# A change to a kernel

A Trainium2 kernel in Tile. Each change is traced through the code before it is run; then its result is given, and at the end why.

## The inputs

From the reference program:

~~~python
kernel_name = 'mk_adaln_ffn_d1_seqx_r2_f89b1b'
~~~

The reference program's inputs, by name, type and shape:

~~~text
x: float32 [8, 1024, 512]
cond_512: float32 [8, 256]
L0_cond_weight: float32 [512, 512]
L0_cond_bias: float32 [512]
L0_cond_affine_w: float32 [512, 256]
L0_cond_affine_b: float32 [512]
L0_ffn_router_w: float32 [64, 512]
L0_ffn_e_bias: float32 [64]
L0_ffn_gate_w: float32 [64, 512, 256]
L0_ffn_up_w: float32 [64, 512, 256]
L0_ffn_down_w: float32 [64, 256, 512]
L0_ffn_sh_gate_w: float32 [512, 1024]
L0_ffn_sh_up_w: float32 [512, 1024]
L0_ffn_sh_down_w: float32 [1024, 512]
~~~

## The kernel

This version passes the check below.

~~~python
from collections import deque
from contextlib import ExitStack
import concourse.bass as bass
import concourse.tile as tile
from concourse import mybir
from concourse._compat import with_exitstack
from concourse.masks import make_identity
F32 = mybir.dt.float32
F32R = mybir.dt.float32r
BF16 = mybir.dt.bfloat16
I32 = mybir.dt.int32
AF = mybir.ActivationFunctionType
ALU = mybir.AluOpType
AX = mybir.AxisListType
SYNC = mybir.DependencyInfo(mybir.DependencyClass.Sync, mybir.DependencyReason.DATA)
P = 128
C = 512
NB8 = 8
TOK = 8192
NG = 16
E = 64
H = 256
HS = 1024
CAP = TOK
SLOTS = 4
T_ALL = 576
T_STATIC = 528
BLOCK = 8
AHEAD = 3
@with_exitstack
def kernel_body(
    ctx: ExitStack,
    tc: tile.TileContext,
    x: bass.AP,
    cond_w: bass.AP,
    weight: bass.AP,
    bias: bass.AP,
    affine_w: bass.AP,
    affine_b: bass.AP,
    router_w: bass.AP,
    e_bias: bass.AP,
    gate_w: bass.AP,
    up_w: bass.AP,
    down_w: bass.AP,
    sh_gate_w: bass.AP,
    sh_up_w: bass.AP,
    sh_down_w: bass.AP,
    out: bass.AP,
):
    nc = tc.nc
    xf = x.rearrange("b l c -> (b l) c")
    EN = mybir.EngineType
    ordered = ExitStack()
    ordered.enter_context(tc.manual_schedule(engines={EN.PE, EN.Activation, EN.DVE, EN.SP}))
    dram = ctx.enter_context(tc.tile_pool(name="dram", bufs=1, space=bass.MemoryType.DRAM))
    wd = dram.tile([E, P, 6144], F32, name="wd")
    yd = dram.tile([TOK + P, C], F32, name="yd")
    tab = dram.tile([E * CAP + P, 2], I32, name="tab")
    const = ctx.enter_context(tc.tile_pool(name="const", bufs=1))
    psum = ctx.enter_context(tc.tile_pool(name="psum", bufs=1, space=bass.MemoryType.PSUM))
    def ps_gu(name):
        return psum.tile([P, 512], F32, tag="gu", bufs=2, name=name)
    def ps_dn(name):
        return psum.tile([P, 512], F32, tag="dn", bufs=4, name=name)
    def ps_tr(name):
        return psum.tile([P, 512], F32, tag="tr", bufs=1, name=name)
    def ps_rt(name):
        return psum.tile([P, 512], F32, tag="rt", bufs=1, name=name)
    idf = const.tile([P, P], F32, name="idf")
    make_identity(nc, idf)
    ones_bf = const.tile([P, P], BF16, name="ones_bf")
    nc.gpsimd.memset(ones_bf, 1.0)
    tri_bf = const.tile([P, P], BF16, name="tri_bf")
    nc.gpsimd.affine_select(
        tri_bf, ones_bf, pattern=[[1, P]], compare_op=ALU.is_gt, fill=0.0, base=0, channel_multiplier=-1
    )
    jmask = const.tile([P, 8, 8], F32, name="jmask")
    nc.gpsimd.memset(jmask, 0.0)
    for j in range(1, 8):
        nc.gpsimd.memset(jmask[:, j, 0:j], 1.0)
    base = const.tile([P, E], F32, name="base")
    base0 = const.tile([P, E], F32, name="base0")
    ebias = const.tile([P, E], F32, name="ebias")
    vals = const.tile([P, NG * 32, 2], I32, name="vals")
    posi = const.tile([P, NG * 32], I32, name="posi")
    low = const.tile([E, E], F32, name="low")
    onesf = const.tile([E, E], F32, name="onesf")
    nc.gpsimd.memset(onesf, 1.0)
    nc.gpsimd.affine_select(
        low, onesf, pattern=[[-1, E]], compare_op=ALU.is_gt, fill=0.0, base=0, channel_multiplier=1
    )
    eid64 = const.tile([E, 1], F32, name="eid64")
    nc.gpsimd.iota(eid64, pattern=[[0, 1]], base=-64 * 64, channel_multiplier=64, allow_small_or_imprecise_dtypes=True)
    wsp = ctx.enter_context(ExitStack())
    rpool = wsp.enter_context(tc.tile_pool(name="rpool", bufs=1))
    wpool = wsp.enter_context(tc.tile_pool(name="wpool", bufs=1))
    shp = wsp.enter_context(tc.tile_pool(name="shp", bufs=1))
    apool = wsp.enter_context(tc.tile_pool(name="apool", bufs=1))
    shw = {}
    def sh_load(j):
        gu = shp.tile([P, 2, 2, 512], F32R, name=f"shgu_{j}")
        for k, w_ in ((0, sh_gate_w), (1, sh_up_w)):
            rg = wpool.tile([P, 512], F32, tag="raw", bufs=3, name=f"shrg_{j}_{k}")
            nc.sync.dma_start(
                rg.rearrange("p (c f) -> p c f", c=4), w_[:, j * P : j * P + P].rearrange("(c p) f -> p c f", p=P)
            )
            nc.scalar.copy(gu[:, k, 0], rg)
            nc.vector.tensor_tensor(gu[:, k, 1], rg, gu[:, k, 0].bitcast(F32), ALU.subtract)
        rd = wpool.tile([P, 512], F32, tag="raw", bufs=3, name=f"shrd_{j}")
        nc.sync.dma_start(rd, sh_down_w[j * P : j * P + P, :])
        dn = shp.tile([P, 2, 512], F32R, name=f"shdn_{j}")
        nc.scalar.copy(dn[:, 0], rd)
        nc.vector.tensor_tensor(dn[:, 1], rd, dn[:, 0].bitcast(F32), ALU.subtract)
        shw[j] = (gu, dn)
    wth = apool.tile([P, 4, C], F32R, name="wth")
    wtl = apool.tile([P, 4, C], F32R, name="wtl")
    st = apool.tile([P, 4, NB8], F32, name="st")
    dt_ = apool.tile([P, 4, NB8], F32, name="dt_")
    bia = apool.tile([P, 4], F32, name="bia")
    rwt = apool.tile([P, 4, E], F32, name="rwt")
    xr = {}
    def x_load(g):
        xr[g] = []
        for t in range(4):
            v = apool.tile([P, C], F32, tag="xy", bufs=4, name=f"xr_{g}_{t}")
            r = g * 512 + t * P
            nc.sync.dma_start(v, xf[r : r + P, :])
            xr[g].append(v)
    aw = []
    for q in range(2):
        a_ = apool.tile([P, 2, 256], F32, tag="io", bufs=4, name=f"aw_{q}")
        nc.sync.dma_start(a_, affine_w[q * 256 : q * 256 + 256, :].rearrange("(q p) d -> p q d", p=P))
        aw.append(a_)
    cw = apool.tile([NB8, 256], F32, tag="sg", name="cw")
    nc.sync.dma_start(cw, cond_w)
    ab = apool.tile([P, 4], F32, name="ab")
    nc.sync.dma_start(ab, affine_b.rearrange("(q p) -> p q", p=P))
    wr = []
    for q in range(4):
        a_ = apool.tile([P, C], F32, tag="yh", bufs=4, name=f"wr_{q}")
        nc.sync.dma_start(a_, weight[q * P : q * P + P, :])
        wr.append(a_)
    x_load(0)
    nc.sync.dma_start(bia, bias.rearrange("(q p) -> p q", p=P))
    rw = apool.tile([E, C], F32, tag="y1", name="rw")
    nc.sync.dma_start(rw, router_w)
    nc.sync.dma_start(ebias, e_bias.rearrange("(o e) -> o e", o=1).to_broadcast((P, E)))
    awt = [apool.tile([P, C], F32, tag="io", bufs=4, name=f"awt_{d}") for d in range(2)]
    cwt = apool.tile([P, 2, NB8], F32, name="cwt")
    for d in range(2):
        pt = ps_gu(f"pawt_{d}")
        for q in range(4):
            nc.tensor.transpose(pt[:, q * P : q * P + P], aw[q // 2][:, q % 2, d * P : d * P + P], idf)
        nc.scalar.copy(awt[d], pt)
        pc = ps_rt(f"pcwt_{d}")
        nc.tensor.transpose(pc[:, :NB8], cw[:, d * P : d * P + P], idf[:NB8, :NB8])
        nc.vector.tensor_copy(cwt[:, d, :], pc[:, :NB8])
    pst = ps_rt("pst")
    for q in range(4):
        for d in range(2):
            nc.tensor.matmul(
                pst[:, q * NB8 : q * NB8 + NB8], awt[d][:, q * P : q * P + P], cwt[:, d, :], start=d == 0, stop=d == 1
            )
    for q in range(4):
        nc.vector.tensor_scalar(
            st[:, q, :], pst[:, q * NB8 : q * NB8 + NB8], 1.0 / 16.0, ab[:, q : q + 1], ALU.mult, ALU.add
        )
    s2 = apool.tile([P, 4, NB8], F32, name="s2")
    nc.vector.tensor_tensor(s2, st, st, ALU.mult)
    wt2 = [apool.tile([P, C], F32, tag="yl", bufs=4, name=f"wt2_{cc}") for cc in range(4)]
    for cc in range(4):
        pt = ps_dn(f"pwt_{cc}")
        for q in range(4):
            nc.tensor.transpose(pt[:, q * P : q * P + P], wr[q][:, cc * P : cc * P + P], idf)
        nc.scalar.copy(wth[:, cc, :], pt)
        nc.vector.tensor_tensor(wtl[:, cc, :], pt, wth[:, cc, :].bitcast(F32), ALU.subtract)
        nc.scalar.activation(wt2[cc], pt, AF.Square)
    xh = [None] * 4
    xl = [None] * 4
    def xt(g, cc):
        b = g // 2
        pt = ps_tr(f"xt_{g}_{cc}")
        for t in range(4):
            nc.tensor.transpose(pt[:, t * P : t * P + P], xr[g][t][:, cc * P : cc * P + P], idf)
        h_ = apool.tile([P, 512], F32R, tag="xh", bufs=4, name=f"xh_{g}_{cc}")
        l_ = apool.tile([P, 512], F32R, tag="xl", bufs=4, name=f"xl_{g}_{cc}")
        s = st[:, cc, b : b + 1]
        nc.scalar.activation(h_, pt, AF.Copy, scale=s)
        nc.vector.scalar_tensor_tensor(l_, pt, s, h_.bitcast(F32), ALU.mult, ALU.subtract)
        xh[cc], xl[cc] = h_, l_
    for cc in range(4):
        xt(0, cc)
    pd = ps_rt("pd")
    for q in range(4):
        for cc in range(4):
            nc.tensor.matmul(
                pd[:, q * NB8 : q * NB8 + NB8], wt2[cc][:, q * P : q * P + P], s2[:, cc, :], start=cc == 0, stop=cc == 3
            )
    dv = apool.tile([P, 32], F32, name="dv")
    nc.vector.tensor_scalar(dv, pd[:, :32], 1e-8, None, ALU.add)
    dq = apool.tile([P, 32], F32, name="dq")
    nc.scalar.activation(dq, dv, AF.Sqrt)
    d0 = apool.tile([P, 32], F32, name="d0")
    nc.vector.reciprocal(d0, dq)
    d1 = apool.tile([P, 32], F32, name="d1")
    nc.vector.tensor_tensor(d1, d0, d0, ALU.mult)
    nc.vector.tensor_tensor(d1, d1, dv, ALU.mult)
    nc.vector.tensor_scalar(d1, d1, -0.5, 1.5, ALU.mult, ALU.add)
    nc.vector.tensor_tensor(dt_.rearrange("p q b -> p (q b)"), d0, d1, ALU.mult)
    pr = ps_rt("pr")
    for cc in range(4):
        nc.tensor.transpose(pr[:, cc * E : cc * E + E], rw[:, cc * P : cc * P + P], idf[:E, :E])
    nc.vector.tensor_copy(rwt.rearrange("p c e -> p (c e)"), pr[:, : 4 * E])
    unit_raw = {}
    def unit_load(u):
        e, k = divmod(u, 6)
        raw = wpool.tile([P, 512], F32, tag="raw", bufs=3, name=f"raw_{u}")
        if k < 4:
            nc.sync.dma_start(raw[:, 0:H], gate_w[e, k * P : k * P + P, :])
            nc.sync.dma_start(raw[:, H : 2 * H], up_w[e, k * P : k * P + P, :])
        else:
            nc.sync.dma_start(raw, down_w[e, (k - 4) * P : (k - 4) * P + P, :])
        unit_raw[u] = raw
    def unit_split(u):
        raw = unit_raw.pop(u)
        sp_ = wpool.tile([P, 2, 512], F32R, tag="split", bufs=3, name=f"split_{u}")
        nc.scalar.copy(sp_[:, 0, :], raw)
        nc.vector.tensor_tensor(sp_[:, 1, :], raw, sp_[:, 0, :].bitcast(F32), ALU.subtract)
        return sp_
    n_units = 6 * E
    ustate = {"load": 0, "split": 0, "store": None, "acc": 0.0}
    def unit_step():
        if ustate["split"] >= n_units and ustate["store"] is None:
            return
        if ustate["store"] is not None:
            u, sp_ = ustate["store"]
            e, k = divmod(u, 6)
            nc.sync.dma_start(wd[e, :, k * 1024 : k * 1024 + 1024], sp_.rearrange("p b f -> p (b f)").bitcast(F32))
            ustate["store"] = None
        if ustate["split"] < ustate["load"]:
            u = ustate["split"]
            ustate["store"] = (u, unit_split(u))
            ustate["split"] += 1
        while ustate["load"] < min(n_units, ustate["split"] + 3):
            unit_load(ustate["load"])
            ustate["load"] += 1
    routing = deque()
    rate = [0.0]
    def advance():
        if routing:
            try:
                next(routing[0])
            except StopIteration:
                routing.popleft()
    def fill(n=1):
        for _ in range(n):
            advance()
        ustate["acc"] += rate[0]
        while ustate["acc"] >= 1.0:
            ustate["acc"] -= 1.0
            unit_step()
    scatters = []
    def route(g, lg):
        sc = rpool.tile([P, 256], F32, tag="sc", name=f"sc_{g}")
        nc.scalar.activation(sc, lg[:, :256], AF.Sigmoid)
        sb = rpool.tile([P, 256], F32, tag="r1", name=f"sb_{g}")
        nc.vector.tensor_tensor(
            sb.rearrange("p (t e) -> p t e", t=4),
            sc.rearrange("p (t e) -> p t e", t=4),
            ebias.unsqueeze(1).to_broadcast((P, 4, E)),
            ALU.add,
        )
        yield
        v = sb.rearrange("p (g i) -> p g i", i=8)
        h1 = rpool.tile([P, 32, 4], F32, tag="r2", name=f"h1_{g}")
        l1 = rpool.tile([P, 32, 4], F32, tag="r3", name=f"l1_{g}")
        nc.vector.tensor_tensor(h1, v[:, :, 0:4], v[:, :, 4:8], ALU.max)
        nc.vector.tensor_tensor(l1, v[:, :, 0:4], v[:, :, 4:8], ALU.min)
        h2 = rpool.tile([P, 32, 2], F32, tag="h2", name=f"h2_{g}")
        m2 = rpool.tile([P, 32, 2], F32, tag="m2", name=f"m2_{g}")
        l2 = rpool.tile([P, 32, 2], F32, tag="l2", name=f"l2_{g}")
        nc.vector.tensor_tensor(h2, h1[:, :, 0:2], h1[:, :, 2:4], ALU.max)
        nc.vector.tensor_tensor(m2, h1[:, :, 0:2], h1[:, :, 2:4], ALU.min)
        nc.vector.tensor_tensor(l2, l1[:, :, 0:2], l1[:, :, 2:4], ALU.max)
        nc.vector.tensor_tensor(l2, l2, m2, ALU.max)
        yield
        h3 = rpool.tile([P, 32, 1], F32, tag="h3", name=f"h3_{g}")
        m3 = rpool.tile([P, 32, 1], F32, tag="m3", name=f"m3_{g}")
        l3 = rpool.tile([P, 32, 1], F32, tag="l3", name=f"l3_{g}")
        nc.vector.tensor_tensor(h3, h2[:, :, 0:1], h2[:, :, 1:2], ALU.max)
        nc.vector.tensor_tensor(m3, h2[:, :, 0:1], h2[:, :, 1:2], ALU.min)
        nc.vector.tensor_tensor(l3, l2[:, :, 0:1], l2[:, :, 1:2], ALU.max)
        nc.vector.tensor_tensor(l3, l3, m3, ALU.max)
        gs = rpool.tile([P, 4, 8], F32, tag="gs", name=f"gs_{g}")
        nc.vector.tensor_tensor(gs.rearrange("p t i -> p (t i)"), h3.rearrange("p g o -> p (g o)"), l3.rearrange("p g o -> p (g o)"), ALU.add)
        yield
        gi = gs.unsqueeze(2).to_broadcast((P, 4, 8, 8))
        gj = gs.unsqueeze(3).to_broadcast((P, 4, 8, 8))
        gt = rpool.tile([P, 4, 8, 8], F32, tag="r2", name=f"gt_{g}")
        ge = rpool.tile([P, 4, 8, 8], F32, tag="r3", name=f"ge_{g}")
        nc.vector.tensor_tensor(gt, gi, gj, ALU.is_gt)
        nc.vector.tensor_tensor(ge, gi, gj, ALU.is_ge)
        yield
        nc.vector.tensor_tensor(
            ge.rearrange("p t j i -> p t (j i)"),
            ge.rearrange("p t j i -> p t (j i)"),
            jmask.rearrange("p j i -> p (j i)").unsqueeze(1).to_broadcast((P, 4, 64)),
            ALU.mult,
        )
        nc.vector.tensor_tensor(
            gt.rearrange("p t j i -> p (t j i)"), gt.rearrange("p t j i -> p (t j i)"), ge.rearrange("p t j i -> p (t j i)"), ALU.max
        )
        yield
        cnt = rpool.tile([P, 32], F32, tag="cnt", name=f"cnt_{g}")
        nc.vector.tensor_reduce(cnt, gt.rearrange("p t j i -> p (t j) i"), AX.X, ALU.add)
        pen = rpool.tile([P, 32], F32, tag="pen", name=f"pen_{g}")
        nc.vector.tensor_scalar(pen, cnt, 3.5, -1.0e30, ALU.is_gt, ALU.mult)
        msk = rpool.tile([P, 256], F32, tag="r3", name=f"msk_{g}")
        nc.vector.tensor_tensor(
            msk.rearrange("p (g i) -> p g i", i=8), v, pen.unsqueeze(2).to_broadcast((P, 32, 8)), ALU.add
        )
        yield
        mx = rpool.tile([P, 32], F32, tag="mx", name=f"mx_{g}")
        mr = rpool.tile([P, 256], F32, tag="r2", name=f"mr_{g}")
        for t in range(4):
            nc.vector.max(mx[:, t * 8 : t * 8 + 8], msk[:, t * E : t * E + E])
            if t == 1:
                yield
        for t in range(4):
            nc.vector.match_replace(mr[:, t * E : t * E + E], mx[:, t * 8 : t * 8 + 8], msk[:, t * E : t * E + E], -3.0e38)
            if t % 2 == 1:
                yield
        sel = rpool.tile([P, 256], BF16, tag="sel", name=f"sel_{g}")
        nc.vector.tensor_tensor(sel, mr, msk, ALU.is_lt)
        yield
        yield
        rk = ps_rt(f"rk_{g}")
        for t in range(4):
            for s in range(t + 1):
                nc.tensor.matmul(
                    rk[:, t * E : t * E + E],
                    tri_bf if s == t else ones_bf,
                    sel[:, s * E : s * E + E],
                    start=s == 0,
                    stop=s == t,
                )
        for s in range(4):
            nc.tensor.matmul(rk[:, 256 : 256 + E], ones_bf, sel[:, s * E : s * E + E], start=s == 0, stop=s == 3)
        yield
        pos = rpool.tile([P, 256], F32, tag="r1", name=f"pos_{g}")
        nc.vector.tensor_tensor(
            pos.rearrange("p (t e) -> p t e", t=4),
            rk[:, :256].rearrange("p (t e) -> p t e", t=4),
            base.unsqueeze(1).to_broadcast((P, 4, E)),
            ALU.add,
        )
        nc.vector.tensor_tensor(base, rk[:, 256 : 256 + E], base, ALU.add)
        nc.vector.tensor_tensor(pos, pos, sel, ALU.mult)
        yield
        p8 = rpool.tile([P, 32], F32, tag="p8", name=f"p8_{g}")
        for t in range(4):
            nc.vector.max(p8[:, t * 8 : t * 8 + 8], pos[:, t * E : t * E + E])
            if t == 1:
                yield
        nc.vector.tensor_scalar(posi[:, g * 32 : g * 32 + 32], p8, -1.0, None, ALU.add)
        w8 = rpool.tile([P, 32], F32, tag="w8", name=f"w8_{g}")
        jk = rpool.tile([P, E], F32, tag="jk", name=f"jk_{g}")
        for t in range(4):
            for k in range(8):
                i = t * 8 + k
                nc.vector.scalar_tensor_tensor(
                    jk, pos[:, t * E : t * E + E], p8[:, i : i + 1], sc[:, t * E : t * E + E], ALU.is_equal, ALU.mult, accum_out=w8[:, i : i + 1]
                )
                if k % 4 == 3:
                    yield
        den = rpool.tile([P, 4], F32, tag="den", name=f"den_{g}")
        nc.vector.tensor_reduce(den, w8.rearrange("p (t k) -> p t k", t=4), AX.X, ALU.add)
        nc.vector.tensor_scalar(den, den, 1e-20, None, ALU.add)
        nc.vector.reciprocal(den, den)
        nc.vector.tensor_tensor(
            vals[:, g * 32 : g * 32 + 32, 1].bitcast(F32).rearrange("p (t k) -> p t k", t=4),
            w8.rearrange("p (t k) -> p t k", t=4),
            den.unsqueeze(2).to_broadcast((P, 4, 8)),
            ALU.mult,
        )
        for i in range(g * 32, g * 32 + 32):
            d = nc.gpsimd.indirect_dma_start(
                tab[:, :], bass.IndirectOffsetOnAxis(ap=posi[:, i : i + 1], axis=0), vals[:, i, :], None
            )
            if scatters:
                tc.declare_no_dep(d.ins, group="tab", reason="every position is written once")
            tc.add_to_no_dep_group("tab", d.ins)
            scatters.append(d.ins)
    def cond(g):
        yts, yhs, yls = [], [], []
        b = g // 2
        for oc in range(4):
            p_ = ps_gu(f"cond_{g}_{oc}")
            n = 0
            for a_, b_ in ((wth, xh), (wtl, xh), (wth, xl)):
                for cc in range(4):
                    nc.tensor.matmul(p_, a_[:, cc, oc * P : oc * P + P], b_[cc], start=n == 0, stop=n == 11)
                    n += 1
            y1 = apool.tile([P, 512], F32, tag="y1", name=f"y1_{g}_{oc}")
            nc.scalar.activation(y1, p_, AF.Identity, bias=bia[:, oc : oc + 1], scale=dt_[:, oc, b : b + 1])
            yt = apool.tile([P, 512], F32, tag="xy", bufs=4, name=f"yt_{g}_{oc}")
            nc.vector.tensor_scalar(yt, y1, 256.0, -256.0, ALU.min, ALU.max)
            yh = apool.tile([P, 512], F32R, tag="yh", bufs=4, name=f"yh_{g}_{oc}")
            yl = apool.tile([P, 512], F32R, tag="yl", bufs=4, name=f"yl_{g}_{oc}")
            nc.scalar.copy(yh, yt)
            nc.vector.tensor_tensor(yl, yt, yh.bitcast(F32), ALU.subtract)
            yts.append(yt)
            yhs.append(yh)
            yls.append(yl)
            fill()
        return yts, yhs, yls
    def rows(g, t, yts, lg):
        pt = ps_tr(f"yr_{g}_{t}")
        for oc in range(4):
            nc.tensor.transpose(pt[:, oc * P : oc * P + P], yts[oc][:, t * P : t * P + P], idf)
        for oc in range(4):
            nc.tensor.matmul(
                lg[:, t * E : t * E + E], yts[oc][:, t * P : t * P + P], rwt[:, oc, :], start=oc == 0, stop=oc == 3
            )
        yr = apool.tile([P, 512], F32, tag="io", bufs=4, name=f"yr_{g}_{t}")
        nc.scalar.copy(yr, pt)
        r = g * 512 + t * P
        nc.sync.dma_start(yd[r : r + P, :], yr)
    def gu_half(g, j, half, yh, yl):
        gu = shw[j][0]
        p_ = ps_gu(f"gu_{g}_{j}_{half}")
        n = 0
        for b_, m_ in ((0, yh), (1, yh), (0, yl)):
            for cc in range(4):
                nc.tensor.matmul(p_, gu[:, half, b_, cc * P : cc * P + P], m_[cc], start=n == 0, stop=n == 11)
                n += 1
        return p_
    def hidden(g, j, pg, pu):
        sg = apool.tile([P, 512], F32, tag="sg", name=f"sg_{g}_{j}")
        nc.scalar.activation(sg, pg, AF.Silu)
        nc.vector.tensor_tensor(sg, sg, pu, ALU.mult)
        hh = apool.tile([P, 512], F32R, tag="hh", bufs=2, name=f"hh_{g}_{j}")
        hl = apool.tile([P, 512], F32R, tag="hl", bufs=2, name=f"hl_{g}_{j}")
        nc.scalar.copy(hh, sg)
        nc.vector.tensor_tensor(hl, sg, hh.bitcast(F32), ALU.subtract)
        return hh, hl
    def sh_down(j, pd_, hh, hl):
        dn = shw[j][1]
        for t in range(4):
            for n, (a_, b_) in enumerate(((hh, 0), (hh, 1), (hl, 0))):
                nc.tensor.matmul(
                    pd_[t], a_[:, t * P : t * P + P], dn[:, b_, :], start=j == 0 and n == 0, stop=j == 7 and n == 2
                )
    def shared_out(g, pd_):
        for t in range(4):
            r = g * 512 + t * P
            xb = apool.tile([P, 512], F32, tag="io", bufs=4, name=f"xb_{g}_{t}")
            nc.sync.dma_start(xb, xf[r : r + P, :])
            nc.vector.tensor_tensor(xb, pd_[t], xb, ALU.add)
            nc.sync.dma_start(out[r : r + P, :], xb)
    iot = apool.tile([P, E], I32, name="iot")
    nc.gpsimd.iota(iot, pattern=[[CAP, E]], base=1, channel_multiplier=0)
    nc.vector.tensor_copy(base, iot)
    nc.vector.tensor_copy(base0, iot)
    tokid = apool.tile([P, NG * 4, 8], I32, tag="hh", bufs=2, name="tokid")
    nc.gpsimd.iota(tokid, pattern=[[P, NG * 4], [0, 8]], base=0, channel_multiplier=1)
    nc.vector.tensor_copy(vals[:, :, 0], tokid.rearrange("p a k -> p (a k)"))
    zrow = apool.tile([P, C], F32, tag="sg", name="zrow")
    nc.vector.memset(zrow, 0.0)
    padrow = apool.tile([P, P, 2], I32, tag="hh", bufs=2, name="padrow")
    nc.vector.memset(padrow, 0)
    padid = apool.tile([P, P], I32, tag="hl", bufs=2, name="padid")
    nc.gpsimd.iota(padid, pattern=[[1, P]], base=TOK, channel_multiplier=0)
    nc.vector.tensor_copy(padrow[:, :, 0], padid)
    for j in range(8):
        sh_load(j)
    nc.sync.dma_start(yd[TOK : TOK + P, :], zrow)
    nc.sync.dma_start(out[TOK : TOK + P, :], zrow)
    nc.sync.dma_start(
        tab[0 : E * CAP, :].rearrange("(p a j) s -> p a (j s)", p=P, j=P),
        padrow.rearrange("p j s -> p (j s)").unsqueeze(1).to_broadcast((P, 32, 2 * P)),
    )
    nc.sync.dma_start(
        tab[E * CAP :, :].rearrange("(o j) s -> o (j s)", o=1), padrow[0:1].rearrange("p j s -> p (j s)")
    )
    ys = cond(0)
    rate[0] = 1.22
    for g in range(NG):
        yts, yhs, yls = ys
        lg = ps_rt(f"lg_{g}")
        pd_ = None
        hs = None
        for j in range(8):
            pg = gu_half(g, j, 0, yhs, yls)
            if j < 2:
                rows(g, 2 * j, yts, lg)
            fill()
            pu = gu_half(g, j, 1, yhs, yls)
            if j < 2:
                rows(g, 2 * j + 1, yts, lg)
            if j == 1:
                routing.append(route(g, lg))
                if g + 1 < NG:
                    x_load(g + 1)
            if j > 0:
                if pd_ is None:
                    pd_ = [ps_dn(f"dn_{g}_{t}") for t in range(4)]
                sh_down(j - 1, pd_, *hs)
            hs = hidden(g, j, pg, pu)
            fill(2)
            if g + 1 < NG and 3 <= j < 7:
                xt(g + 1, j - 3)
        if g + 1 < NG:
            while routing:
                advance()
            ys = cond(g + 1)
        sh_down(7, pd_, *hs)
        shared_out(g, pd_)
    while routing:
        fill()
    while ustate["split"] < n_units or ustate["store"] is not None:
        unit_step()
    wsp.close()
    mainp = ctx.enter_context(tc.tile_pool(name="mainp", bufs=1))
    met = mainp.tile([1, 4, T_ALL], I32, name="met")
    metp = mainp.tile([1, T_ALL], I32, name="metp")
    ntot = mainp.tile([1, 1], I32, name="ntot")
    with tc.tile_pool(name="mpool", bufs=1) as mp:
        def mt(shape, name, dt=F32):
            return mp.tile(shape, dt, name=name)
        irow = mt([E, T_ALL], "irow")
        nc.gpsimd.iota(irow, pattern=[[1, T_ALL]], base=0, channel_multiplier=0, allow_small_or_imprecise_dtypes=True)
        cf = mt([P, E], "cf")
        nc.vector.tensor_tensor(cf, base, base0, ALU.subtract)
        ci = mt([P, E], "ci", I32)
        nc.vector.tensor_scalar(ci, cf, float(P - 1), None, ALU.add)
        cs = mt([P, E], "cs", I32)
        nc.vector.tensor_scalar(cs, ci, 7, None, ALU.arith_shift_right)
        nt = mt([P, E], "nt")
        nc.vector.tensor_copy(nt, cs)
        total = mt([P, 1], "total")
        nc.vector.tensor_reduce(total, nt, AX.X, ALU.add)
        nc.vector.tensor_copy(ntot, total[0:1])
        ntr = nt[0:E, :]
        pc = ps_tr("pntc")
        nc.tensor.transpose(pc[0:E, :P], nt, idf)
        ntc = mt([E, 1], "ntc")
        nc.vector.tensor_copy(ntc, pc[0:E, 0:1])
        ne = mt([E, E], "ne")
        m_ = mt([E, 1], "m_")
        nc.vector.tensor_scalar(ne, ntr, 0.5, None, ALU.is_gt)
        nc.vector.tensor_reduce(m_, ne, AX.X, ALU.add)
        c1 = mt([E, E], "c1")
        nc.vector.tensor_scalar(c1, ntr, ntc, None, ALU.is_gt)
        c2 = mt([E, E], "c2")
        nc.vector.scalar_tensor_tensor(c2, ntr, ntc, low, ALU.is_equal, ALU.mult)
        nc.vector.tensor_tensor(c1, c1, c2, ALU.add)
        rk = mt([E, 1], "rk")
        nc.vector.tensor_reduce(rk, c1, AX.X, ALU.add)
        up_ = mt([E, 1], "up_")
        nc.vector.tensor_scalar(up_, rk, 2.0, None, ALU.mult)
        dn_ = mt([E, 1], "dn_")
        nc.vector.tensor_scalar(dn_, m_, 2.0, -1.0, ALU.mult, ALU.add)
        nc.vector.tensor_tensor(dn_, dn_, up_, ALU.subtract)
        pz = mt([E, 1], "pz")
        nc.vector.tensor_tensor(pz, up_, dn_, ALU.min)
        dg = mt([E, E], "dg")
        nc.vector.tensor_scalar(dg, idf[0:E, 0:E], pz, None, ALU.mult)
        pp = ps_rt("ppos")
        nc.tensor.matmul(pp[0:E, 0:E], onesf, dg, start=True, stop=True)
        sta = mt([E, 1], "sta")
        nc.vector.scalar_tensor_tensor(c2, pp[0:E, 0:E], pz, ntr, ALU.is_lt, ALU.mult, accum_out=sta)
        end = mt([E, 1], "end")
        nc.vector.tensor_tensor(end, sta, ntc, ALU.add)
        nz = mt([E, 1], "nz")
        nc.vector.tensor_scalar(nz, ntc, 0.5, None, ALU.is_gt)
        pzi = mt([E, 1], "pzi", I32)
        nc.vector.tensor_copy(pzi, pz)
        nc.vector.tensor_scalar(pzi, pzi, SLOTS - 1, None, ALU.bitwise_and)
        cols = mt([E, 4], "cols")
        nc.vector.tensor_tensor(cols[:, 0:1], eid64, sta, ALU.subtract)
        nc.vector.tensor_scalar(cols[:, 1:2], eid64, 1.0 / 64.0, 64.0, ALU.mult, ALU.add)
        nc.vector.tensor_copy(cols[:, 2:3], pzi)
        nc.vector.memset(cols[:, 3:4], 1.0)
        ind = mt([E, T_ALL], "ind")
        nc.vector.tensor_scalar(ind, irow, sta, None, ALU.is_ge)
        nc.vector.scalar_tensor_tensor(ind, irow, end, ind, ALU.is_lt, ALU.mult)
        fst = mt([E, T_ALL], "fst")
        nc.vector.tensor_scalar(fst, irow, sta, nz, ALU.is_equal, ALU.mult)
        iv = mt([1, T_ALL], "iv")
        for a0, a1 in ((0, 512), (512, T_ALL)):
            n = a1 - a0
            pv = ps_gu(f"pv_{a0}")
            nc.tensor.matmul(pv[0:1, :n], cols[:, 3:4], ind[:, a0:a1], start=True, stop=True)
            nc.vector.tensor_tensor(iv[:, a0:a1], pv[0:1, :n], irow[0:1, a0:a1], ALU.mult)
            po_ = ps_gu(f"pof_{a0}")
            nc.tensor.matmul(po_[0:1, :n], cols[:, 0:1], ind[:, a0:a1], start=True, stop=True)
            nc.vector.tensor_tensor(iv[:, a0:a1], po_[0:1, :n], iv[:, a0:a1], ALU.add)
            nc.vector.tensor_scalar(met[:, 0, a0:a1], iv[:, a0:a1], float(E * CAP // P), float(P), ALU.add, ALU.mult)
            pe = ps_dn(f"pe_{a0}")
            nc.tensor.matmul(pe[0:1, :n], cols[:, 1:2], ind[:, a0:a1], start=True, stop=True)
            nc.scalar.copy(met[:, 1, a0:a1], pe[0:1, :n])
            pl = ps_dn(f"pl_{a0}")
            nc.tensor.matmul(pl[0:1, :n], cols[:, 2:3], ind[:, a0:a1], start=True, stop=True)
            nc.scalar.copy(met[:, 2, a0:a1], pl[0:1, :n])
            nc.vector.tensor_copy(metp[:, a0:a1], pl[0:1, :n])
            pf = ps_dn(f"pf_{a0}")
            nc.tensor.matmul(pf[0:1, :n], cols[:, 3:4], fst[:, a0:a1], start=True, stop=True)
            nc.scalar.copy(met[:, 3, a0:a1], pf[0:1, :n])
    wsl = mainp.tile([P, SLOTS, 6144], F32R, name="wsl")
    first_idx = [True]
    def routed(t0, t1, tag, relax):
        s_ = {}
        done = {}
        def wload(i):
            e = nc.sync.value_load(met[0:1, 1, i : i + 1], min_val=0, max_val=E - 1)
            s = nc.sync.value_load(met[0:1, 2, i : i + 1], min_val=0, max_val=SLOTS - 1)
            f = nc.sync.value_load(met[0:1, 3, i : i + 1], min_val=0, max_val=1)
            d = nc.sync.dma_start(
                wsl[:, bass.ds(s, 1), :].bitcast(F32), wd[bass.ds(e, 1)].rearrange("o p f -> p o f"), cond=f
            )
            s_[i]["w"] = d.ins
            if relax:
                keep = []
                if i - SLOTS >= t0:
                    tc.add_manual_dep(d.ins, done[i - SLOTS].name, SYNC, reason="slot is free")
                    keep = [done[i - SLOTS]]
                if done:
                    tc.declare_no_dep(d.ins, group=tag + "m", keep=keep, reason="another slot")
                if i > t0:
                    tc.declare_no_dep(d.ins, group=tag + "w", reason="another slot")
                tc.add_to_no_dep_group(tag + "w", d.ins)
        def gather(i):
            off = nc.sync.value_load(met[0:1, 0, i : i + 1], min_val=0, max_val=E * CAP)
            ix = mainp.tile([P, 2], I32, tag="ix", bufs=8, name=f"ix_{i}")
            d = nc.sync.dma_start(ix, tab[bass.ds(off, P), :])
            if first_idx[0]:
                first_idx[0] = False
                for sc_ in scatters:
                    tc.add_manual_dep(d.ins, sc_.name, SYNC, reason="positions are written")
            xg = mainp.tile([P, C], F32, tag="xg", bufs=AHEAD + 1, name=f"xg_{i}")
            nc.gpsimd.indirect_dma_start(xg, None, yd[:, :], bass.IndirectOffsetOnAxis(ap=ix[:, 0:1], axis=0))
            s_[i] = {"ix": ix, "xg": xg}
        def turn(i):
            xg = s_[i]["xg"]
            pt = ps_tr(f"pt_{i}")
            for c in range(4):
                nc.tensor.transpose(pt[:, c * P : c * P + P], xg[:, c * P : c * P + P], idf)
            h_ = mainp.tile([P, 512], F32R, tag="gxh", bufs=2, name=f"gxh_{i}")
            l_ = mainp.tile([P, 512], F32R, tag="gxl", bufs=2, name=f"gxl_{i}")
            nc.scalar.copy(h_, pt)
            nc.vector.tensor_tensor(l_, pt, h_.bitcast(F32), ALU.subtract)
            s_[i]["x"] = (h_, l_)
        def up(i):
            h_, l_ = s_[i]["x"]
            sl = nc.tensor.value_load(metp[0:1, i : i + 1], min_val=0, max_val=SLOTS - 1)
            s_[i]["sl"] = sl
            mms = s_[i]["mm"] = []
            p_ = ps_gu(f"pg_{i}")
            n = 0
            for a_, b_ in ((h_, 0), (h_, 1), (l_, 0)):
                for c in range(4):
                    o = c * 1024 + b_ * 512
                    mms.append(
                        nc.tensor.matmul(
                            p_,
                            a_[:, c * P : c * P + P],
                            wsl[:, bass.ds(sl, 1), o : o + 512].rearrange("p o f -> p (o f)"),
                            start=n == 0,
                            stop=n == 11,
                        ).ins
                    )
                    n += 1
            sg = mainp.tile([P, H], F32, tag="gsg", bufs=2, name=f"gsg_{i}")
            nc.scalar.activation(sg, p_[:, 0:H], AF.Silu)
            hf = mainp.tile([P, H], F32, tag="ghf", bufs=2, name=f"ghf_{i}")
            nc.vector.tensor_tensor(hf, sg, p_[:, H : 2 * H], ALU.mult)
            s_[i]["h"] = hf
        def turn_h(i):
            hf = s_[i]["h"]
            pt = ps_rt(f"ph_{i}")
            for c in range(2):
                nc.tensor.transpose(pt[:, c * P : c * P + P], hf[:, c * P : c * P + P], idf)
            h_ = mainp.tile([P, H], F32R, tag="ghh", bufs=2, name=f"ghh_{i}")
            l_ = mainp.tile([P, H], F32R, tag="ghl", bufs=2, name=f"ghl_{i}")
            nc.scalar.copy(h_, pt[:, :H])
            nc.vector.tensor_tensor(l_, pt[:, :H], h_.bitcast(F32), ALU.subtract)
            s_[i]["hs"] = (h_, l_)
        def down(i):
            h_, l_ = s_[i]["hs"]
            sl = s_[i]["sl"]
            mms = s_[i]["mm"]
            p_ = ps_dn(f"po_{i}")
            n = 0
            for a_, b_ in ((h_, 0), (h_, 1), (l_, 0)):
                for c in range(2):
                    o = 4096 + c * 1024 + b_ * 512
                    mms.append(
                        nc.tensor.matmul(
                            p_,
                            a_[:, c * P : c * P + P],
                            wsl[:, bass.ds(sl, 1), o : o + 512].rearrange("p o f -> p (o f)"),
                            start=n == 0,
                            stop=n == 5,
                        ).ins
                    )
                    n += 1
            if relax:
                for q, m in enumerate(mms):
                    tc.add_to_no_dep_group(tag + "m", m)
                    if q == 0:
                        tc.add_manual_dep(m, s_[i]["w"].name, SYNC, reason="weights")
                    tc.declare_no_dep(m, group=tag + "w", keep=[s_[i]["w"]] if q == 0 else [], reason="another slot")
                done[i] = mms[-1]
            ix = s_[i]["ix"]
            o_ = mainp.tile([P, C], F32, tag="go", bufs=3, name=f"go_{i}")
            nc.scalar.activation(o_, p_, AF.Copy, scale=ix[:, 1:2].bitcast(F32))
            nc.gpsimd.indirect_dma_start(
                out[:, :], bass.IndirectOffsetOnAxis(ap=ix[:, 0:1], axis=0), o_, None, compute_op=ALU.add
            )
        for i in range(t0 - AHEAD, t1 + 1):
            if t0 <= i + AHEAD < t1:
                gather(i + AHEAD)
            if t0 <= i + SLOTS - 2 < t1:
                wload(i + SLOTS - 2)
            if i == t0 - 1:
                turn(t0)
            if t0 <= i < t1:
                up(i)
                if i + 1 < t1:
                    turn(i + 1)
            if t0 <= i - 1:
                down(i - 1)
            if t0 <= i < t1:
                turn_h(i)
    ordered.close()
    ctx.enter_context(tc.manual_schedule())
    routed(0, T_STATIC, "r", True)
    n_tiles = nc.values_load(ntot[0:1, 0:1], min_val=0, max_val=T_ALL)
    with ExitStack() as nest:
        for t in range(T_STATIC, T_ALL, BLOCK):
            nest.enter_context(tc.If(n_tiles > t))
            routed(t, t + BLOCK, f"b{t}", False)
_INS = [
    "x",
    "cond_512",
    "L0_cond_weight",
    "L0_cond_bias",
    "L0_cond_affine_w",
    "L0_cond_affine_b",
    "L0_ffn_router_w",
    "L0_ffn_e_bias",
    "L0_ffn_gate_w",
    "L0_ffn_up_w",
    "L0_ffn_down_w",
    "L0_ffn_sh_gate_w",
    "L0_ffn_sh_up_w",
    "L0_ffn_sh_down_w",
]
def kernel(**inputs):
    import numpy as _np
    import concourse.bacc as _bacc
    import concourse.tile as _tile
    from concourse import mybir as _mybir
    from concourse.bass_utils import run_bass_kernel_spmd as _run
    nc = _bacc.Bacc("TRN2", target_bir_lowering=False, num_devices=1)
    arrays, args = {}, []
    for name in _INS:
        a = _np.ascontiguousarray(inputs[name])
        arrays[f"in_{name}_dram"] = a
        args.append(nc.dram_tensor(f"in_{name}_dram", a.shape, _mybir.dt.from_np(a.dtype), kind="ExternalInput").ap())
    args.append(nc.dram_tensor("out_0_dram", (TOK + P, C), F32, kind="ExternalOutput").ap())
    with _tile.TileContext(nc) as tc:
        kernel_body(tc, *args)
    r = _run(nc, [arrays], core_ids=[0])
    return r.results[0]["out_0_dram"][:TOK].reshape(inputs["x"].shape)
~~~

## The check

Each version is built for the chip and then run in the instruction-level simulator with its race detector on. The run must end, and the outputs must be finite and agree with the reference within bounds. A version can fail by a data race, a semaphore race, a deadlock, NaN or inf, wrong values, a read of memory that it has not written, or a refusal by the build. The simulator fills memory that was never written with NaN and refuses most reads of bytes that still belong to an earlier tile. Tile gives a tile its slot at its first write; tiles of one tag take their slots in the order in which the code first writes them, while other ready work may be reordered; a deadlock over slots is found when the kernel is built.

## Change 1, to the kernel above

~~~diff
--- before.py
+++ after.py
@@ -22,11 +22,11 @@
 H = 256
 HS = 1024
 CAP = TOK
-SLOTS = 4
+SLOTS = 6
 T_ALL = 576
 T_STATIC = 528
 BLOCK = 8
-AHEAD = 3
+AHEAD = 5
 @with_exitstack
 def kernel_body(
     ctx: ExitStack,
@@ -128,7 +128,7 @@
             xr[g].append(v)
     aw = []
     for q in range(2):
-        a_ = apool.tile([P, 2, 256], F32, tag="io", bufs=4, name=f"aw_{q}")
+        a_ = apool.tile([P, 2, 256], F32, tag="xb", bufs=3, name=f"aw_{q}")
         nc.sync.dma_start(a_, affine_w[q * 256 : q * 256 + 256, :].rearrange("(q p) d -> p q d", p=P))
         aw.append(a_)
     cw = apool.tile([NB8, 256], F32, tag="sg", name="cw")
@@ -142,10 +142,10 @@
         wr.append(a_)
     x_load(0)
     nc.sync.dma_start(bia, bias.rearrange("(q p) -> p q", p=P))
-    rw = apool.tile([E, C], F32, tag="y1", name="rw")
+    rw = apool.tile([E, C], F32, tag="hh", bufs=2, name="rw")
     nc.sync.dma_start(rw, router_w)
     nc.sync.dma_start(ebias, e_bias.rearrange("(o e) -> o e", o=1).to_broadcast((P, E)))
-    awt = [apool.tile([P, C], F32, tag="io", bufs=4, name=f"awt_{d}") for d in range(2)]
+    awt = [apool.tile([P, C], F32, tag="xb", bufs=3, name=f"awt_{d}") for d in range(2)]
     cwt = apool.tile([P, 2, NB8], F32, name="cwt")
     for d in range(2):
         pt = ps_gu(f"pawt_{d}")
@@ -401,10 +401,9 @@
                 for cc in range(4):
                     nc.tensor.matmul(p_, a_[:, cc, oc * P : oc * P + P], b_[cc], start=n == 0, stop=n == 11)
                     n += 1
-            y1 = apool.tile([P, 512], F32, tag="y1", name=f"y1_{g}_{oc}")
-            nc.scalar.activation(y1, p_, AF.Identity, bias=bia[:, oc : oc + 1], scale=dt_[:, oc, b : b + 1])
             yt = apool.tile([P, 512], F32, tag="xy", bufs=4, name=f"yt_{g}_{oc}")
-            nc.vector.tensor_scalar(yt, y1, 256.0, -256.0, ALU.min, ALU.max)
+            nc.scalar.activation(yt, p_, AF.Identity, bias=bia[:, oc : oc + 1], scale=dt_[:, oc, b : b + 1])
+            nc.vector.tensor_scalar(yt, yt, 256.0, -256.0, ALU.min, ALU.max)
             yh = apool.tile([P, 512], F32R, tag="yh", bufs=4, name=f"yh_{g}_{oc}")
             yl = apool.tile([P, 512], F32R, tag="yl", bufs=4, name=f"yl_{g}_{oc}")
             nc.scalar.copy(yh, yt)
@@ -412,7 +411,8 @@
             yts.append(yt)
             yhs.append(yh)
             yls.append(yl)
-            fill()
+            if oc < 3:
+                fill()
         return yts, yhs, yls
     def rows(g, t, yts, lg):
         pt = ps_tr(f"yr_{g}_{t}")
@@ -422,7 +422,7 @@
             nc.tensor.matmul(
                 lg[:, t * E : t * E + E], yts[oc][:, t * P : t * P + P], rwt[:, oc, :], start=oc == 0, stop=oc == 3
             )
-        yr = apool.tile([P, 512], F32, tag="io", bufs=4, name=f"yr_{g}_{t}")
+        yr = apool.tile([P, 512], F32, tag="yr", bufs=2, name=f"yr_{g}_{t}")
         nc.scalar.copy(yr, pt)
         r = g * 512 + t * P
         nc.sync.dma_start(yd[r : r + P, :], yr)
@@ -451,13 +451,20 @@
                 nc.tensor.matmul(
                     pd_[t], a_[:, t * P : t * P + P], dn[:, b_, :], start=j == 0 and n == 0, stop=j == 7 and n == 2
                 )
+    xbs = {}
+    def xb_load(g, t):
+        r = g * 512 + t * P
+        xb = apool.tile([P, 512], F32, tag="xb", bufs=3, name=f"xb_{g}_{t}")
+        nc.sync.dma_start(xb, xf[r : r + P, :])
+        xbs[g, t] = xb
     def shared_out(g, pd_):
         for t in range(4):
             r = g * 512 + t * P
-            xb = apool.tile([P, 512], F32, tag="io", bufs=4, name=f"xb_{g}_{t}")
-            nc.sync.dma_start(xb, xf[r : r + P, :])
+            xb = xbs.pop((g, t))
             nc.vector.tensor_tensor(xb, pd_[t], xb, ALU.add)
             nc.sync.dma_start(out[r : r + P, :], xb)
+            if t == 0:
+                xb_load(g, 3)
     iot = apool.tile([P, E], I32, name="iot")
     nc.gpsimd.iota(iot, pattern=[[CAP, E]], base=1, channel_multiplier=0)
     nc.vector.tensor_copy(base, iot)
@@ -507,6 +514,9 @@
                     pd_ = [ps_dn(f"dn_{g}_{t}") for t in range(4)]
                 sh_down(j - 1, pd_, *hs)
             hs = hidden(g, j, pg, pu)
+            if j == 5:
+                for t in range(3):
+                    xb_load(g, t)
             fill(2)
             if g + 1 < NG and 3 <= j < 7:
                 xt(g + 1, j - 3)
@@ -521,10 +531,10 @@
     while ustate["split"] < n_units or ustate["store"] is not None:
         unit_step()
     wsp.close()
-    mainp = ctx.enter_context(tc.tile_pool(name="mainp", bufs=1))
-    met = mainp.tile([1, 4, T_ALL], I32, name="met")
-    metp = mainp.tile([1, T_ALL], I32, name="metp")
-    ntot = mainp.tile([1, 1], I32, name="ntot")
+    metpool = ctx.enter_context(tc.tile_pool(name="metpool", bufs=1))
+    met = metpool.tile([1, 4, T_ALL], I32, name="met")
+    metp = metpool.tile([1, T_ALL], I32, name="metp")
+    ntot = metpool.tile([1, 1], I32, name="ntot")
     with tc.tile_pool(name="mpool", bufs=1) as mp:
         def mt(shape, name, dt=F32):
             return mp.tile(shape, dt, name=name)
@@ -574,13 +584,15 @@
         nc.vector.tensor_tensor(end, sta, ntc, ALU.add)
         nz = mt([E, 1], "nz")
         nc.vector.tensor_scalar(nz, ntc, 0.5, None, ALU.is_gt)
-        pzi = mt([E, 1], "pzi", I32)
-        nc.vector.tensor_copy(pzi, pz)
-        nc.vector.tensor_scalar(pzi, pzi, SLOTS - 1, None, ALU.bitwise_and)
+        pq = mt([E, 1], "pq", I32)
+        nc.vector.tensor_scalar(pq, pz, 43.0, None, ALU.mult)
+        nc.vector.tensor_scalar(pq, pq, 8, None, ALU.arith_shift_right)
+        slot = mt([E, 1], "slot")
+        nc.vector.scalar_tensor_tensor(slot, pq, float(-SLOTS), pz, ALU.mult, ALU.add)
         cols = mt([E, 4], "cols")
         nc.vector.tensor_tensor(cols[:, 0:1], eid64, sta, ALU.subtract)
         nc.vector.tensor_scalar(cols[:, 1:2], eid64, 1.0 / 64.0, 64.0, ALU.mult, ALU.add)
-        nc.vector.tensor_copy(cols[:, 2:3], pzi)
+        nc.vector.tensor_copy(cols[:, 2:3], slot)
         nc.vector.memset(cols[:, 3:4], 1.0)
         ind = mt([E, T_ALL], "ind")
         nc.vector.tensor_scalar(ind, irow, sta, None, ALU.is_ge)
@@ -607,6 +619,7 @@
             pf = ps_dn(f"pf_{a0}")
             nc.tensor.matmul(pf[0:1, :n], cols[:, 3:4], fst[:, a0:a1], start=True, stop=True)
             nc.scalar.copy(met[:, 3, a0:a1], pf[0:1, :n])
+    mainp = ctx.enter_context(tc.tile_pool(name="mainp", bufs=1))
     wsl = mainp.tile([P, SLOTS, 6144], F32R, name="wsl")
     first_idx = [True]
     def routed(t0, t1, tag, relax):
~~~

### Trace

**Step 1. Hunks in order.**
- `SLOTS` 4→6 and `AHEAD` 3→5: sizes of `wsl` and `xg`, offsets in `routed`, slot arithmetic.
- `aw`, `awt`: tag `io` (4) → `xb` (3). `rw`: tag `y1` → `hh` (2).
- `cond`: `y1` is gone; ACT writes `yt` and DVE clamps it in place. The fourth `fill()` is skipped.
- `yr`: own tag, 2 buffers.
- `xb`: loaded early by `xb_load`, tag `xb`, 3 buffers. t=0..2 load at `j == 5`; t=3 loads inside `shared_out`.
- `met`, `metp`, `ntot` move to `metpool`; `mainp` opens after `mpool` closes.
- Slot number: `pz & 3` becomes pz − 6·((43·pz)>>8), through `pq` and `slot`.

**Step 2. Space, first phase.** Is this phase near the limit? Shared weights take 8·12288 = 98304 bytes, and with the rest it is close to 208 KiB, so the difference matters. Removed: `io` 4·2048 and `y1` 2048, 10240 in all. Added: `xb` 3·2048 and `yr` 2·2048, 10240 in all. `rw` is 2048 bytes, the size `hh` already has. The difference is zero bytes.

**Step 3. Space, second phase.** `wsl` is 6·6144·4 = 147456. `xg` is 6·2048 = 12288, `gxh`+`gxl` 8192, the four H-wide tags 8192, `go` 6144, `ix` about 256: 182528 together. `metpool` is 9216+2304+32 = 11552. `const` is 512+8·256+4096+2048+32 = 8736. Total 202816. The Trainium skill's SBUF page gives about 208 KiB usable, 212992 bytes, so roughly 10 KiB remains. `mpool` is closed before `mainp` opens.

**Step 4. Tag `xb` at the start.** `aw_0`, `aw_1`, `awt_0` fill three slots. `awt_1` needs `aw_0` released. Could that form a cycle? The last reads of `aw_0` are the `pawt_1` transposes, and `nc.scalar.copy(awt[d], pt)` for d=1 already needs those transposes. Everything it waits for stands earlier in code order, so it fits.

**Step 5. Tag `xb` in the loop.** For g=0, j=5, `xb_0_0..2` take the slots of `aw_1`, `awt_0`, `awt_1`, whose last readers (pawt and `pst` matmuls) are long issued. In `shared_out`, t=0 adds, stores, and then `xb_load(g, 3)` waits for the release of `xb_g_0` by that store, which precedes it on SP. DVE's t=1 and t=2 adds use tiles already loaded; t=3 reads `xbs[g,3]`, inserted at t=0. For g=1, j=5 the three loads need `xb_0_1..3` stored, all issued at the end of g=0. For g=15 the keys are the same. There is no backward wait.

**Step 6. Tag `hh`.** The order is `rw`, `tokid`, `padrow`, then `hh_0_0`. `rw` and `tokid` take two slots. `padrow`'s memset needs `rw` released; its last reads are the `pr` transposes, earlier in code. `hh_0_0` and `hh_0_1` wait for the `vals` copy and the `tab` DMA, both before the group loop. No cycle forms.

**Step 7. `yt` in place.** `nc.scalar.activation(yt, p_, AF.Identity, ...)` writes, DVE reads and writes the same addresses, then `nc.scalar.copy(yh, yt)` and `tensor_tensor(yl, ...)` follow. `yt_{g+1}_0` needs `xr_{g+1}` slots released by `xt` at j=3..6, before `cond(g+1)`. Overlap is exact, element by element, so the shifted-overlap hazard of 2×_2P on the VectorE page does not arise. Values equal the old ones.

**Step 8. Missing `fill`, `yr` with 2.** Does the split work still finish? `while ustate["split"] < n_units or ustate["store"] is not None` drains the remainder, and routing is drained before `cond`. `yr` number 2 waits for store 0, issued earlier on SP. Both close.

**Step 9. Slot arithmetic.** For pz=6k: 258k/256 has floor k for the range. For pz=6k−1: (258k−43)/256 < k while 2k < 43, and k ≤ 11. Samples: pz=5 gives 215>>8=0, slot 5; pz=59 gives 2537>>8=9, slot 5; pz=63 gives 2709>>8=10, slot 3. Products are exact in fp32. Empty experts give negative pz, yet finite numbers, and `ind`'s columns are zero for them because `end` equals `sta`. `slot` mixes int32 `pq` with fp32 `pz`; the VectorE page says integer operands are converted to fp32, exact here. All operands start at partition 0 in SBUF. Values 0..5 satisfy `max_val=SLOTS - 1`.

**Step 10. `routed` trips.** At i=−5: `gather(0)`; i=−4: `gather(1)`, `wload(0)`, with `s_[0]` present. i=−1: `gather(4)`, `wload(3)`, `turn(0)`. i=0: `wload(4)`, `up(0)`. i=1: `wload(5)`, `done` still empty, then `up(1)`, `down(0)`. i=2: `wload(6)` uses `done[0]`, set at i=1. Middle i=100: `wload(104)` uses `done[98]`, set at 99. Last: `wload(527)` at i=523. A `KeyError` does not occur.

**Step 11. Is `done[i-6]` enough?** If tile i is the first of expert position q, positions q−5..q−1 hold at least five tiles, so q−6 ends at tile i−6 or before. PE matmuls complete in program order per the TensorE page, so the wait on its last matmul suffices. A tile with f=0 writes nothing, and its weights were awaited by an earlier tile's first matmul.

**Step 12. Buffers with five ahead.** `gather(i+5)` reuses `xg(i-1)`, read by `turn(i-1)` at trip i−2. It reuses `ix(i-3)`, last read by `down(i-3)` at trip i−2. Both are earlier.

**Step 13. More loads in flight on shared DMA semaphores.** With eight hardware lanes and two SP DMAs a tile, `wload(i+8)` may share a lane with `wload(i+4)` not yet consumed. Does that race? The start of this same program already queues more than eight SP loads (`aw`, `cw`, `ab`, `wr`, `x_load`) with no consumer between, so lane reuse is something the framework must order by itself, which its taking over of all semaphores covers.

**Step 14. Moved pool.** `wsl` may lie over `mpool` bytes. Its first write, `wload(0)`, carries the release waits; `declare_no_dep` starts at `i > t0` and only against the group. Later writes follow on SP's queue, behind that wait.

**Step 15. `If` blocks.** t0=528: gathers at 523.., `wload(528)` at 524, all dependences kept as `relax` is False. `wload(i+4)` replaces tiles up to i−2, whose `down` is issued.

**Step 16. Weighing.** No fault was found. The riskiest new access is the six-slot `wload` under removed dependences, closed by `tc.add_manual_dep(d.ins, done[i - SLOTS].name, SYNC, ...)`. What remains is lane handling and the mixed dtype operand. The forecast is that it passes.

Verdict before the run: it passes the check (chance of passing: 86 in 100).

### Result

The version passed the check.

## Why change 1 passed

A near version deadlocked:

~~~text
DeadlockException: Deadlock detected!
Tile shrg_1_0_314 (needed by I-315, InstDMACopy from kernel.py::104) is waiting for a slot of tag 'raw' of pool 'wpool' (bufs=3); all of that tag's slots are held by shrd_0_308, shrg_0_0_300, shrg_0_1_304.
Tile pr_279 (needed by I-280, InstMatmult from kernel.py::212) is waiting for a slot of tag 'rt' of pool 'psum' (bufs=1); all of that tag's slots are held by pd_251.
Tile xl_0_3_248 (needed by I-250, InstTensorScalarPtr from kernel.py::189) is waiting for a slot of tag 'xl' of pool 'apool' (bufs=4); all of that tag's slots are held by rw_140, xl_0_0_221, xl_0_1_230, xl_0_2_239.
[cut]
~~~

From that version to this one:

~~~diff
--- before.py
+++ after.py
@@ -143,5 +143,5 @@
     x_load(0)
     nc.sync.dma_start(bia, bias.rearrange("(q p) -> p q", p=P))
-    rw = apool.tile([E, C], F32, tag="xl", bufs=4, name="rw")
+    rw = apool.tile([E, C], F32, tag="hh", bufs=2, name="rw")
     nc.sync.dma_start(rw, router_w)
     nc.sync.dma_start(ebias, e_bias.rearrange("(o e) -> o e", o=1).to_broadcast((P, E)))
~~~

The riskiest spot is where `rw` sits. It stays live until the four `pr` transposes, and `pr` uses tag `rt`, which has one buffer and is held by `pd` until DVE runs the `dv` add. A tile that reuses `rw`'s slot and is first written by DVE must therefore be written after that point in DVE's order.

The near version breaks this with `tag="xl", bufs=4`. `rw` plus `xl_0_0`, `xl_0_1`, `xl_0_2` fill the tag, so `xl_0_3` (I-250, the DVE `scalar_tensor_tensor` in `xt`) waits for `rw`. The message prints both waits: `xl_0_3` on a tag holding `rw_140`, and `pr` on `pd_251`. The code supplies the remaining link: under `manual_schedule`, DVE keeps code order, so `dv` stands behind I-250 and `pd` is never freed. The `raw` line is likely a consequence, since the `sh_load` subtractions on DVE stand behind it too.

With `rw = apool.tile([E, C], F32, tag="hh", bufs=2, name="rw")`, `tokid` takes the second slot. The first tile that needs `rw`'s slot is `padrow`, whose memset follows both the `dv` add and the `pr` copy in DVE's order. The rule, from the code and the message: a slot's next writer must not precede, on an in-order engine, work that the old tile's last reader needs.

The trace in hindsight. The forecast was right. Step 6 decided it: `padrow` is the first to need `rw`'s slot, and the `pr` transposes come earlier. It did not follow the one-buffer `rt` tag through `pd` to `dv`, the link that the near version's message exposes. Recounted: 10240 bytes removed and added, 202816 bytes in the second phase, slots 5, 5 and 3 for 5, 59 and 63, `wload(104)` with `done[98]`. No step's conclusion is false, though step 9 says the columns of `ind` where it means the rows: `ind` is `[E, T_ALL]`, so an empty expert is a row of zeros. Step 13 rests on a guess about how the framework orders shared DMA lanes; the result settles it for the checker on this input only, and the chip is not run.

To carry over. When a start-up tile is moved to another tag, find the first tile that will need its slot, and check that this tile's writer does not stand, on an in-order engine, before work the old tile's last reader waits for, one-buffer PSUM tags included.
